# A change to a kernel

A Trainium2 kernel in raw Bass. Each change is traced through the code before it is run; then its result is given, and at the end why.

## The inputs

From the reference program:

~~~python
kernel_name = 'mk_gnn_ffn_d2_gnn_r16_70a71f'
~~~

The reference program's inputs, by name, type and shape:

~~~text
x: float32 [6250, 256]
src: int32 [100000]
dst: int32 [100000]
edge_attr_64: float32 [100000, 64]
L0_gnn_u: float32 [64, 128]
L0_gnn_W1: float32 [448, 512]
L0_gnn_b1: float32 [512]
L0_gnn_W2: float32 [512, 256]
L0_gnn_b2: float32 [256]
L0_ffn_Wr: float32 [256, 8]
L0_ffn_br: float32 [8]
L0_ffn_W1: float32 [8, 256, 512]
L0_ffn_b1: float32 [8, 512]
L0_ffn_W2: float32 [8, 512, 256]
L0_ffn_b2: float32 [8, 256]
L0_ffn_gamma: float32 [256]
L0_ffn_beta: float32 [256]
L1_gnn_W: float32 [256, 256]
L1_ffn_gate_w: float32 [256, 8]
L1_ffn_gate_b: float32 [8]
L1_ffn_w1: float32 [8, 256, 1024]
L1_ffn_b1: float32 [8, 1024]
L1_ffn_w2: float32 [8, 1024, 256]
L1_ffn_b2: float32 [8, 256]
~~~

## The kernel

This version passes the check below. Parts that the changes do not touch are left out, as marked.

~~~python
import concourse.bass as bass
from concourse import mybir
from contextlib import ExitStack
NODES, EDGES, D, DE, DG = 6250, 100000, 256, 64, 128
P = 125
T, ET = NODES // P, EDGES // P
GT = 2
G, N = T // GT, GT * P
EB = 10
B = ET // EB
K = 5
HID0, HID1, HID2 = 512, 512, 1024
E, CAP = 8, 977
SLOTS = 1000
ST = SLOTS // P
# ... lines 16 to 20 left out
CT = 10
# ... lines 22 to 25 left out
XW = D + 4
# ... lines 27 to 29 left out
    def __init__(self, sem=None):
        self.sem, self.base, self.k = sem, 0, 0
# ... lines 32 to 36 left out
def in_turns(eng, steps, body, total, head, tail, unit, first=0):
    per = 0
    for g in range(first, first + head):
        had = steps.value()
        body(g)
        per = steps.value() - had
    start = steps.value()
    with eng.Fori((first + head) // unit, (total - tail) // unit) as i:
        for s in range(unit):
            g = i * unit + s
            steps.base, steps.k = start + (g - first - head) * per, 0
            body(g, s)
            assert steps.k == per
    steps.base, steps.k = start + (total - tail - first - head) * per, 0
    for g in range(total - tail, total):
        body(g)
# ... lines 53 to 59 stand in the diff
        def sb(name, shape, dt=f32):
# ... lines 61 to 66 stand in the diff
        node_sum = [dram(f"node_sum{k}", NODES + P, D) for k in range(K)]
# ... lines 68 to 82 stand in the diff
        src_f = sb("src_f", [P, ET])
        dst_f = sb("dst_f", [P, ET])
        idx_a = sb("idx_a", [P, 2, EB], u32)
        idx_b = sb("idx_b", [P, 2, EB], u32)
        ident = sb("ident", [128, 128])
        before = sb("before", [P, P])
# ... lines 89 to 99 left out
        words = sb("words", [1, MB], i32)
        walk = sb("walk", [T, 6])
        walk_i = sb("walk_i", [T, 1], i32)
# ... lines 103 to 106 left out
        in_order = sb("in_order", [1, 1], i32)
        away = sb("away", [P, 2, EB])
        iota_i = sb("iota_i", [P, P], i32)
# ... lines 110 to 143 left out
        b1E = sb("b1E", [128, 2, 8])
        b2E = sb("b2E", [P, 2, D])
        ps = ctx.enter_context(nc.psum_tensor("ps", [128, 8, 512], f32))
# ... lines 147 to 149 left out
        S, o = cut(big, P, o, 2 * EB * P)
# ... lines 151 to 156 left out
        S = S.rearrange("p (s t q) -> p s t q", s=2, t=EB)
# ... lines 158 to 162 left out
        hi, lo = mid[0:P, 0:ET], mid[0:P, ET:2 * ET]
        hl_i = mid[0:P, 2 * ET:3 * ET].bitcast(i32)
        hl_w = mid[0:P, 3 * ET:4 * ET]
        raw_i = mid[0:100, 4 * ET:4 * ET + 2000].bitcast(i32).rearrange("t (k c p) -> t k c p", k=2, c=8)
        raw_f = hT[0:100, 1, :, :].rearrange("t c n -> t (c n)").rearrange("t (k c p) -> t k c p", k=2, c=8)
        w_at = mid[0:P, 1600:1600 + MB * EB]
        t_at = mid[0:P, 2450:2450 + MB * EB]
        step_i = mid[0:P, 3300:3300 + MB * EB]
        step_ii = hits_i = mid[0:P, 8400:8400 + MB * EB].bitcast(i32)
        sel = mid[0:100, 4150:4150 + 4 * MB * EB].rearrange("t (k q) -> t k q", k=4)
        past = mid[0:T - 1, 7550:7550 + MB * EB]
        hits = [mid[0:P, 8400 + k * MB * EB:8400 + (k + 1) * MB * EB] for k in range(2)]
        agg = mid[0:P, 0:T * DC].rearrange("p (t d) -> p t d", t=T)
        part = mid[0:P, 3250:3250 + (K - 1) * CT * DC].rearrange("p (k t d) -> p k t d", k=K - 1, t=CT)
        wA1e = mid[0:DE, 5850:5850 + HID0]
        wA2 = mid[:, 6362:6362 + 4 * D].rearrange("p (c d) -> p c d", c=4)
        hx = mid[:, 7386:7386 + 2 * 4 * N].rearrange("p (s m n) -> p s m n", s=2, m=4)
        wA1x = mid[:, 7386:7386 + 2 * HID0].rearrange("p (c f) -> p c f", c=2)
        wU = mid[:, 8410:8410 + HID0]
        xnT = big[:, 0:2 * NODES].rearrange("p (c n) -> p c n", c=2)
        wB1 = mid[:, 0:2 * 2 * HID1].rearrange("p (c f) -> p c f", c=2)
        wB2 = mid[:, 2048:2048 + 8 * D].rearrange("p (c d) -> p c d", c=8)
# ... lines 185 to 187 left out
        mg = mid[0:P, 0:2 * EB * D].rearrange("p (s t d) -> p s t d", s=2, t=EB)
        ms = mid[0:P, 2 * EB * D:4 * EB * D].rearrange("p (s t d) -> p s t d", s=2, t=EB)
        acc = big[0:P, T * (XW - D):T * XW].rearrange("p (t d) -> p t d", t=T)
        onto = mid[0:P, 5120:5120 + 2 * EB * P].rearrange("p (s t q) -> p s t q", s=2, t=EB)
        off = mid[0:P, 7620:7620 + EB * P].rearrange("p (t q) -> p t q", t=EB)
        tab = mid[0:P, 0:2 * K * GT * D].rearrange("p (s k t d) -> p s k t d", s=2, k=K, t=GT)
        sent = big[0:P, 0:T * XW].rearrange("p (t d) -> p t d", t=T)
        gate = mid[0:P, 5120:5120 + 12 * T * E].rearrange("p (k q) -> p k q", k=12)
        gate3 = gate.rearrange("p k (t e) -> p k t e", t=T)
        g50 = xg[:, :, :, :].rearrange("p s t d -> p (s t d)")[:, 0:16 * T].rearrange("p (k t) -> p k t", k=16)
        sc_idx = sb("sc_idx", [P, T], u32)
        no_token = away[:, 0, 0:ST]
        out_idx = idx_b[:, :, 0:ST]
# ... lines 201 to 206 stand in the diff
        attr = a["edge_attr_64"].rearrange("(t p) d -> p t d", p=P)
        h_v = h_rows.rearrange("(t p) d -> p t d", p=P)
        ns_v = [t[0:NODES, :].rearrange("(t p) d -> p t d", p=P) for t in node_sum]
        es_v = [t[0:NODES, :].rearrange("(t p) d -> p t d", p=P) for t in edge_sum]
        sx_v = slot_x[0:E * SLOTS, :].rearrange("(e p t) d -> e p t d", e=E, t=ST)
# ... lines 212 to 241 left out
        s_mt = [sem(f"msg_scattered{k}") for k in range(K)]
        s_nt = [sem(f"node_tables_in{i}") for i in range(2)]
        s_nadd = sem("node_tables_added")
        s_v3, s_r3, s_x3, s_x3c, s_t3, s_t3e, s_l3, s_l3e = sem("ln3_var"), sem("ln3_rstd"), sem("ln3_rows"), sem("ln3_rows_kept"), sem("ln3_T_in_psum"), sem("ln3_T_in_sbuf"), sem("gate_in_psum"), sem("gate_in_sbuf")
# ... lines 246 to 255 stand in the diff
            steps = Steps()
            sp.dma_start(raw_i[:, 0], a["src"].rearrange("(c t p) -> t c p", c=8, p=P)).then_inc(s_raw, 16)
            sp.dma_start(raw_i[:, 1], a["dst"].rearrange("(c t p) -> t c p", c=8, p=P)).then_inc(s_raw, 16)
            def load_block(b, s=None):
                s = b % 2 if s is None else s
# ... lines 261 to 265 left out
            in_turns(sp, steps, load_block, AHEAD - 4, 2, 0, 2)
# ... lines 267 to 272 left out
            in_turns(sp, steps, load_block, B, 0, 0, 2, first=AHEAD - 4)
# ... lines 274 to 279 left out
            def load_hidden(g, s=None):
                s = g % 2 if s is None else s
# ... lines 282 to 295 left out
            in_turns(sp, steps, load_hidden, G, 0, 3, 2, first=T // CT + 1)
            sp.wait_ge(s_rid, 1)
            for k in range(2):
# ... lines 299 to 303 left out
                with nc.allow_non_contiguous_dma(reason="a bias as a column"):
# ... lines 305 to 307 left out
            def store_h(g, s=None):
                s = g % 2 if s is None else s
                sp.wait_ge(s_hrow, g + 1)
                sp.dma_start(h_v[:, bass.ds(g * GT, GT), :], hb[:, s]).then_inc(s_hw[s], 16)
            in_turns(sp, steps, store_h, G, 2, 3, 2)
            def load_dst(b, s=None):
                s = b % 2 if s is None else s
# ... lines 315 to 320 left out
            def load_tables(g, s=None):
                s = g % 2 if s is None else s
# ... lines 323 to 326 left out
            with sp.If_eq(sp.to_reg(sp.value_load(in_order[0:1, 0:1], min_val=0, max_val=1)), 0):
                in_turns(sp, steps, load_dst, B, 2, 2, 2)
                for k in range(K):
                    sp.wait_ge(s_mt[k], 16 * EB // K * B)
                in_turns(sp, steps, load_tables, G, 2, 3, 2)
            def store_x3(g, s=None):
                n = bass.ds(g * GT, GT)
                sp.wait_ge(s_v3, g + 1)
                sp.dma_start(out_v[:, n, :], x[:, n, :]).then_inc(s_base, 16)
            in_turns(sp, steps, store_x3, G, 2, 3, 2)
            def load_expert(e, s=None):
                s = e % 2 if s is None else s
                if isinstance(e, int) and e < 2:
                    if e == 0:
# ... lines 341 to 346 stand in the diff
                    sp.dma_start(b1E[:, s], a["L1_ffn_b1"][bass.ds(e, 1)].rearrange("a (c p) -> p (a c)", p=128)).then_inc(s_wE[s], 16)
# ... lines 348 to 354 stand in the diff
            sp.wait_ge(s_base, 16 * G)
            sp.wait_ge(s_zeroed, 16 * SZ)
        @block.scalar
        def _(act):
            steps = Steps()
            act.wait_ge(s_zero, 1)
            z = hT[0:P, 0, :, :].rearrange("p m n -> p (m n)")
# ... lines 362 to 378 left out
            def edge_copy(b, s=None, tiles=0, slots=False):
                s = b % 2 if s is None else s
# ... lines 381 to 384 left out
                act.activation(ma[:, s].rearrange("p (h t) d -> p h (t d)", h=2),
                               ps[0:P, 2 + 2 * s:4 + 2 * s, 0:EB // 2 * DC], ACT.Copy)
                act.activation(idx_a[:, s, :], firsts[:, s], ACT.Copy).then_inc(s_ecp, 1)
# ... lines 388 to 390 left out
                if slots:
                    act.dma_start(sx_z[:, bass.ds(b, 1), :], z[:, 0:4 * XW].unsqueeze(1)).then_inc(s_zeroed, 16)
            in_turns(act, steps, lambda b, s=None: edge_copy(b, s, tiles=2, slots=True), SZ, 2, 0, 2)
            in_turns(act, steps, lambda b, s=None: edge_copy(b, s, tiles=1), T - SZ, 0, 0, 2, first=SZ)
            in_turns(act, steps, edge_copy, AHEAD, 0, 0, 2, first=T - SZ)
# ... lines 396 to 402 left out
            def T0_copy(g, s):
                act.wait_ge(s_t0, g + 1)
                act.activation(xTg[:, s], ps[:, s, 0:2 * N].rearrange("p (c n) -> p c n", c=2), ACT.Copy).then_inc(s_t0e, 1)
            def hidden_x(g, s):
                if not (isinstance(g, int) and g == 0):
                    act.wait_ge(s_hxw, g * 16)
                for m in range(4):
                    act.wait_ge(s_h0, g * 4 + (m + 1))
                    act.activation(hT[:, s, m, :], ps[:, 6 + m % 2, 0:N], ACT.Identity, bias=biasA[:, m:m + 1]).then_inc(s_hx, 1)
                act.wait_ge(s_hx, g * 4 + 4)
                act.dma_start(hid_x[bass.ds(g, 1)].rearrange("a p (m n) -> p (a m) n", m=4), hT[:, s, 0:4, :]).then_inc(s_hxw, 16)
# ... lines 414 to 423 left out
            def aT_copy(g, s):
                act.wait_ge(s_aT, g + 1)
                act.activation(aT[:, s], ps[0:DE, 6, s * N:(s + 1) * N], ACT.Copy).then_inc(s_aTe, 1)
            def hidden(g, s):
                if not (isinstance(g, int) and g < 2):
                    act.wait_ge(s_o0, g - 1)
                for j in range(2):
                    act.wait_ge(s_hadd, g * 2 + (j + 1))
                    act.activation(hT[:, s, 2 * j:2 * j + 2, :], hx[:, s, 2 * j:2 * j + 2, :], ACT.Relu).then_inc(s_h1e, 1)
# ... lines 433 to 438 left out
            def mlp(g, s=None):
                fixed = isinstance(g, int)
# ... lines 441 to 463 left out
            def h_copy(g, s, turns):
                act.wait_ge(s_t2, g + 1)
                act.activation(xTg[:, s], ps[:, s, 0:2 * N].rearrange("p (c n) -> p c n", c=2), ACT.Copy).then_inc(s_t2e, 1)
                act.wait_ge(s_hm, g + 1)
                if not (isinstance(turns, int) and turns == 0):
                    act.wait_ge(s_hw[s], turns * 16)
# ... lines 470 to 472 left out
            def ffn0(g, s, turns):
                fixed = isinstance(g, int)
                if not (fixed and g < 2):
                    act.wait_ge(s_oB, g - 1)
                for m in range(8):
                    act.wait_ge(s_hB, g * 8 + (m + 1))
                    act.activation(hT[:, s, m, :], ps[:, 2 + m % 2, 0:N], ACT.Gelu, bias=bB1[:, m:m + 1]).then_inc(s_hBe, 1)
# ... lines 480 to 489 left out
            def step_select(b, s=None):
                s = b % 2 if s is None else s
                if not (isinstance(b, int) and b < 2):
                    act.wait_ge(s_pair, (b - 1) * (EB // 2))
                act.activation(idx_a[:, s, :], src_at[:, bass.ds(b * EB, EB)], ACT.Copy).then_inc(s_idx, 1)
                if not (isinstance(b, int) and b == 0):
                    act.wait_ge(s_onto, b)
                for i in range(EB):
                    i_ = act.activation(off[:, i, :], lo_iota[:, :], ACT.Abs, bias=not_dst[:, bass.ds(b * EB + i, 1)])
                i_.then_inc(s_offs, 1)
                act.wait_ge(s_offs, b + 1)
                act.activation(onto[:, s], off, ACT.Relu, bias=1.0, scale=-1.0).then_inc(s_onto, 1)
            def msg_copy(b, s=None):
                s = b % 2 if s is None else s
# ... lines 504 to 507 left out
                act.activation(ms[:, s].rearrange("p (h t) d -> p h (t d)", h=5), ps[0:P, 0:5, :], ACT.Copy).then_inc(s_mcp, 1)
            act.wait_ge(s_sched, 1)
            with act.If_eq(act.to_reg(act.value_load(in_order[0:1, 0:1], min_val=0, max_val=1)), 1):
                in_turns(act, steps, step_select, MB, 2, 3, 2)
            with act.Else():
# ... lines 513 to 516 left out
                in_turns(act, steps, msg_copy, B, 2, 2, 2)
                act.wait_ge(s_fzd, 16 * 8 * K)
            def gate_copy(g, s=None):
                s = g % 2 if s is None else s
                act.wait_ge(s_r3, g + 1)
                n = bass.ds(g * GT, GT)
                act.activation(sent[:, n, 0:D], x[:, n, :], ACT.Copy)
                act.activation(sent[:, n, MEAN:MEAN + 1], mv[:, s, :, 0:1], ACT.Copy)
                act.activation(sent[:, n, RSTD:RSTD + 1], rstd[:, s, :].unsqueeze(2), ACT.Copy).then_inc(s_x3c, 1)
                act.wait_ge(s_t3, g + 1)
                act.activation(xTg[:, s], ps[:, s, 0:2 * N].rearrange("p (c n) -> p c n", c=2), ACT.Copy).then_inc(s_t3e, 1)
# ... lines 528 to 559 stand in the diff
            nc.gpsimd.memset(ident[:, :], 0.0).then_inc(s_pool, steps.up())
            nc.gpsimd.memset(not_first[:, :], 0.0).then_inc(s_pool, steps.up())
            nc.gpsimd.memset(before[:, :], 0.0).then_inc(s_pool, steps.up())
            nc.gpsimd.memset(ones[:, :], 1.0).then_inc(s_pool, steps.up())
            nc.gpsimd.memset(neg_half[:, :], -0.5).then_inc(s_pool, steps.up())
# ... lines 565 to 579 left out
            nc.gpsimd.tensor_scalar(spare[:, :], iota_i[:, 0:1], float(NODES), None, ALU.add).then_inc(s_pool, steps.up())
# ... lines 581 to 592 left out
            def edge_scatter(b, s=None):
                s = b % 2 if s is None else s
                pool.wait_ge(s_ecp, b + 1)
                for i in range(EB):
# ... lines 597 to 599 left out
                    pool.nop(nofuse=True)
                    nc.gpsimd.indirect_dma_start(edge_sum[k], bass.IndirectOffsetOnAxis(idx_a[:, s, i:i + 1], 0),
                                                 ma[:, s, i, :], None, compute_op=ALU.add).then_inc(s_tab[k], 16)
            def root(ready, done, n, out_, in_):
                pool.wait_ge(ready, n)
                nc.gpsimd.tensor_tensor(out_, in_, neg_half[:, 0:in_.shape[1]], ALU.pow).then_inc(done, 1)
# ... lines 606 to 612 left out
            def sum_chunk(c):
                rows = agg[:, c * CT:(c + 1) * CT, :]
                pool.wait_ge(s_part, 16 * K * (c + 1))
                for k in range(K - 1):
                    nc.gpsimd.tensor_tensor(rows, rows, part[:, k], ALU.add).then_inc(s_added, 1)
# ... lines 618 to 630 left out
            in_turns(pool, steps, ffn0_roots, G, 2, 3, 2)
            pool.wait_ge(s_hw[0], 16 * ((G + 1) // 2))
            pool.wait_ge(s_hw[1], 16 * (G // 2))
            def step_gather(b, s=None):
                s = b % 2 if s is None else s
# ... lines 636 to 638 left out
                pool.nop(nofuse=True)
                for i in range(EB):
                    nc.gpsimd.indirect_dma_start(mg[:, s, i, :], None, h_rows, bass.IndirectOffsetOnAxis(idx_a[:, s, i:i + 1], 0)).then_inc(s_gk[s], 16)
            def gather(b, s):
# ... lines 643 to 645 left out
                pool.nop(nofuse=True)
                for i in range(EB):
                    nc.gpsimd.indirect_dma_start(mg[:, s, i, :], None, h_rows, bass.IndirectOffsetOnAxis(idx_a[:, s, i:i + 1], 0)).then_inc(s_ga[s], 16)
            def messages(b, s=None):
                s = b % 2 if s is None else s
# ... lines 651 to 653 left out
                for i in range(EB):
# ... lines 655 to 657 left out
                    pool.nop(nofuse=True)
                    nc.gpsimd.indirect_dma_start(node_sum[k], bass.IndirectOffsetOnAxis(idx_b[:, s, i:i + 1], 0),
                                                 ms[:, s, i, :], None, compute_op=ALU.add).then_inc(s_mt[k], 16)
            with pool.If_eq(pool.to_reg(pool.value_load(in_order[0:1, 0:1], min_val=0, max_val=1)), 1):
                in_turns(pool, steps, step_gather, MB, 2, 3, 2)
            with pool.Else():
                pool.wait_ge(s_fzd, 16 * 8 * K)
                gather(0, 0)
                in_turns(pool, steps, messages, B, 2, 2, 2)
            def gate_roots(g, s=None):
                s = g % 2 if s is None else s
                root(s_v3, s_r3, g + 1, rstd[:, s, :], var[:, s, :])
            in_turns(pool, steps, gate_roots, G, 2, 3, 2)
            pool.wait_ge(s_slots, 1)
# ... lines 672 to 687 stand in the diff
            st = Steps(s_dve)
            unsorted = Steps(s_dvf)
            def settle(c=st):
                dve.wait_ge(c.sem, c.value())
            def settle_fixed():
                settle()
                dve.nop(nofuse=True)
            v.memset(hT[:, 0, :, :], 0.0).then_inc(s_zero, 1)
# ... lines 696 to 704 left out
            v.tensor_copy(hi, hl_i).then_inc(s_dve, st.up())
            settle()
            v.scalar_tensor_tensor(lo, hi, -float(P), dst_f[:, :], ALU.mult, ALU.add).then_inc(s_dve, st.up())
            settle()
            for sign, op, bound in ((-1.0, ALU.is_lt, 0.0), (1.0, ALU.is_ge, float(P))):
                v.tensor_scalar(hl_w, lo, bound, sign, op, ALU.mult).then_inc(s_dve, st.up())
                settle()
                v.tensor_tensor(hi, hi, hl_w, ALU.add).then_inc(s_dve, st.up())
                v.scalar_tensor_tensor(lo, hl_w, -float(P), lo, ALU.mult, ALU.add).then_inc(s_dve, st.up())
                settle()
            def rows_to_add(s, col, rows, done, c=st):
# ... lines 716 to 722 left out
                v.tensor_tensor(rows, dup[:, s], col, ALU.add).then_inc(done, 1)
            def by_turns(body, total, c, first_turn=0):
                body(total[0], 0, total[0] // 2 + 1)
                had = c.value()
                body(total[0] + 1, 1, total[0] // 2 + 1)
                per, start = c.value() - had, c.value()
                with dve.Fori(total[0] // 2 + 1, total[1] // 2) as i:
                    for s in range(2):
                        c.base, c.k = start + (i * 2 + s - 2 - total[0]) * per, 0
                        body(i * 2 + s, s, i + 1)
                        assert c.k == per
                c.base, c.k = start + (total[1] - total[0] - 2) * per, 0
            def edge_select(b, s=None, counts=False):
                s = b % 2 if s is None else s
                dve.wait_ge(s_row[s], uses(b, s, 16))
# ... lines 738 to 742 left out
                if counts:
                    two = bass.ds(b * (2 * EB), 2 * EB)
                    v.tensor_tensor(ohh[:, s], hi_iota[:, :].unsqueeze(1).to_broadcast([P, 2 * EB, T]),
                                    hi[:, two].unsqueeze(2).to_broadcast([P, 2 * EB, T]), ALU.is_equal).then_inc(s_dve, st.up())
# ... lines 747 to 783 left out
            v.tensor_tensor(t_at, step_i, w_at, ALU.subtract).then_inc(s_dve, st.up())
# ... lines 785 to 791 left out
            at = w_at[0:1, :].rearrange("a (b k) -> a b k", k=EB)
            ws = hits[1][0:1, 0:MB * (EB - 1)].rearrange("a (b k) -> a b k", k=EB - 1)
            v.tensor_tensor(ws, at[:, :, 1:EB], at[:, :, 0:EB - 1], ALU.subtract).then_inc(s_dve, st.up())
# ... lines 795 to 799 left out
            v.scalar_tensor_tensor(words[:, :], wsum[:, :], 64.0, at[:, :, 0:1].rearrange("a b k -> a (b k)"), ALU.mult, ALU.add).then_inc(s_dve, st.up())
# ... lines 801 to 803 left out
            v.scalar_tensor_tensor(not_dst[:, :].rearrange("p (h q) -> p h q", h=2), w_at.rearrange("p (h q) -> p h q", h=2), float(P),
                                   ps[0:P, 6:8, 0:MB * EB // 2], ALU.mult, ALU.subtract).then_inc(s_dve, st.up())
# ... lines 806 to 841 left out
            def ln_stats(rows, s, stat_, mv_of, var_, ready):
                dve.nop(nofuse=True)
                for t in range(GT):
                    v.bn_stats(stat_[:, s, t, :], rows(t)).then_inc(s_dve, st.up())
# ... lines 846 to 852 left out
            def edge_means(g, s):
# ... lines 854 to 857 left out
                rows = agg[:, bass.ds(g * GT, GT), :]
                v.tensor_scalar(inv[:, s, :], rows[:, :, DE:DC].rearrange("p t a -> p (t a)"), 1.0, None, ALU.max).then_inc(s_dve, st.up())
# ... lines 860 to 862 left out
                v.tensor_tensor(ag[:, s], rows[:, :, 0:DE], inv[:, s, :].unsqueeze(2).to_broadcast([P, GT, DE]), ALU.mult).then_inc(s_a0, 1)
            def add_hidden(g, s):
                dve.wait_ge(s_hxin[s], uses(g, s, 16))
                for j in range(2):
                    half = hx[:, s, 2 * j:2 * j + 2, :]
                    dve.wait_ge(s_h1, g * 2 + (j + 1))
                    v.tensor_tensor(half, half, ps[:, 2 + j, 0:2 * N].rearrange("p (m n) -> p m n", m=2), ALU.add).then_inc(s_hadd, 1)
# ... lines 870 to 878 left out
            def mlp(g, s=None):
                fixed = isinstance(g, int)
# ... lines 881 to 892 left out
                v.tensor_tensor(xs, xs, yb[:, s], ALU.add).then_inc(s_dve, st.up())
# ... lines 894 to 906 left out
            v.tensor_scalar(mean[:, :], mean[:, :], 1.0 / NODES, None, ALU.mult).then_inc(s_mean, 1)
# ... lines 908 to 910 left out
            def less_max(dst, src_, n):
                v.tensor_reduce(rt[:, 9, 6:7], src_, AX, ALU.max).then_inc(s_dve, st.up())
                settle()
                v.tensor_scalar(dst, src_, rt[:, 9, 6:7], None, ALU.subtract).then_inc(s_e1, 1)
                dve.wait_ge(s_e1x, n)
            def over_sum(dst, src_, at):
                v.reciprocal(rt[:, 9, at + 1:at + 2], rt[:, 9, at:at + 1]).then_inc(s_dve, st.up())
                settle()
                v.tensor_scalar(dst, src_, rt[:, 9, at + 1:at + 2], None, ALU.mult).then_inc(s_dve, st.up())
# ... lines 920 to 922 left out
            v.tensor_scalar(rt[:, 6, :], rt[:, 3, :], float(NODES), None, ALU.mult).then_inc(s_dve, st.up())
# ... lines 924 to 935 left out
            v.tensor_scalar(rt[:, 10, 0:2], rt[:, 13, 0:2], rt[:, 13, 0:1], None, ALU.subtract).then_inc(s_e1, 1)
# ... lines 937 to 945 left out
            def ffn0(g, s=None):
                fixed = isinstance(g, int)
# ... lines 948 to 952 left out
                for t in range(GT):
                    v.tensor_scalar(z[:, t, :], x[:, bass.ds(g * GT + t, 1), :].rearrange("p a d -> p (a d)"),
                                    mv1[:, bass.ds(g * GT + t, 1), 0:1].rearrange("p a d -> p (a d)"),
                                    rstd1[:, bass.ds(g * GT + t, 1)], ALU.subtract, ALU.mult).then_inc(s_dve, st.up())
# ... lines 957 to 964 left out
                for t in range(GT):
                    v.tensor_scalar(z[:, t, :], y[:, t, :], mv[:, s, t, 0:1], rstd[:, s, t:t + 1], ALU.subtract, ALU.mult).then_inc(s_dve, st.up())
# ... lines 967 to 1007 left out
            def sum_tables(g, s, turn):
                c = unsorted
                dve.wait_ge(s_nt[s], turn * (16 * K))
                for k in range(1, K):
                    o_ = acc[:, bass.ds(g * GT, GT), :] if k == K - 1 else yb[:, s]
                    v.tensor_tensor(o_, tab[:, s, 0] if k == 1 else yb[:, s], tab[:, s, k], ALU.add).then_inc(
# ... lines 1014 to 1023 left out
            with dve.Else():
                dve.wait_ge(s_hrow, G)
                v.memset(hT[:, 0, :, :], 0.0).then_inc(s_fz, 1)
# ... lines 1027 to 1064 left out
            def tt(o_, i0, i1, op):
                v.tensor_tensor(o_, i0, i1, op).then_inc(s_dve, st.up())
                settle()
            def ts(o_, i0, c1, c2, op0, op1=ALU.bypass):
                v.tensor_scalar(o_, i0, c1, c2, op0, op1).then_inc(s_dve, st.up())
                settle()
            def red(o_, i_, op):
                v.tensor_reduce(o_, i_, AX, op).then_inc(s_dve, st.up())
# ... lines 1073 to 1078 left out
            v.tensor_tensor(gate3[:, 1], gate3[:, 0], per_token(0), ALU.subtract).then_inc(s_ga1, 1)
# ... lines 1080 to 1099 left out
            tt(gate3[:, 9], gate3[:, 9], gate3[:, 7], ALU.subtract)
# ... lines 1101 to 1104 left out
            v.scalar_tensor_tensor(g50[:, 7, :], g50[:, 4, :], float(SLOTS), g50[:, 5, :], ALU.mult, ALU.add).then_inc(s_dve, st.up())
            settle()
            ts(g50[:, 8, :], n_iota[:, :], float(E * SLOTS), None, ALU.add)
            tt(g50[:, 9, :], g50[:, 7, :], g50[:, 8, :], ALU.subtract)
# ... lines 1109 to 1114 stand in the diff
                for t in range(GT):
# ... lines 1116 to 1123 stand in the diff
                    y, r = yb[:, s], nanw
                    if j == 0:
                        token = xe[:, es, :, TOKEN:TOKEN + 1].rearrange("p t a -> p (t a)")
                        v.tensor_scalar(no_token, token, 0.0, float(NODES + 1), ALU.is_equal, ALU.mult).then_inc(s_dve, st.up())
# ... lines 1128 to 1139 stand in the diff
                    settle()
                    for t in range(GT):
                        i_ = v.tensor_scalar(r[:, 1, t, :], r[:, 0, t, :], xe[:, es, GT * j + t, PROB:PROB + 1], None, ALU.mult)
# ... lines 1143 to 1149 stand in the diff
                    settle()
                    v.tensor_tensor(y, r[:, 2], r[:, 0], ALU.add).then_inc(s_dve, st.up())
                    v.scalar_tensor_tensor(r[:, 3], r[:, 1], -FMAX, r[:, 3], ALU.is_ge, ALU.mult).then_inc(s_dve, st.up())
                    settle_fixed()
                    v.copy_predicated(y, r[:, 3].bitcast(u32), r[:, 1]).then_inc(s_dve, st.up())
# ... lines 1155 to 1166 stand in the diff
            mm, tr = nc.tensor.matmul, nc.tensor.transpose
            pe.wait_ge(s_const, 1)
            pe.wait_ge(s_rawf, 1)
            for k in range(2):
# ... lines 1171 to 1173 left out
            def edge_sums(b, s=None, first=False, counts=False, last=False):
                s = b % 2 if s is None else s
                pe.wait_ge(s_esel, b + 1)
                pe.wait_ge(s_va[s], uses(b, s, 16))
                if not first:
                    pe.wait_ge(s_ecp, b - 1)
                for i in range(2 * EB if counts else 0):
                    mm(ps[0:P, 7, 0:T], ohl[:, s, i, :], ohh[:, s, i, :], start=(first and s == 0 and i == 0), stop=(last and s == 1 and i == 2 * EB - 1))
                for i in range(EB):
                    i_ = mm(ps[0:P, 2 + 2 * s + i // 5, (i % 5) * DC:(i % 5 + 1) * DC], S[:, s, i, :], va[:, s, i, :], start=True, stop=True)
# ... lines 1184 to 1186 left out
            in_turns(pe, steps, lambda b, s=None: edge_sums(b, s, counts=True), HB - 2, 0, 0, 2, first=2)
            edge_sums(HB - 2, counts=True, last=True)
            edge_sums(HB - 1, counts=True, last=True)
            edge_sums(HB)
            pe.wait_ge(s_sch, 1)
            mm(ps[0:T, 6, 0:1], cnt[:, :], ones[:, 0:1], start=True, stop=True).then_inc(s_schp, 1)
            pe.wait_ge(s_sch, 2)
            mm(ps[0:T, 6, 1:2], before[0:T, 0:T], walk[:, 0:1], start=True, stop=False)
            mm(ps[0:T, 6, 1:2], ident[0:T, 0:T], walk[:, 0:1], start=False, stop=True).then_inc(s_schp, 1)
            pe.wait_ge(s_sch, 3)
            for h in range(2):
                q = slice(h * MB * EB // 2, (h + 1) * MB * EB // 2)
                i_ = mm(ps[0:P, h, 0:MB * EB // 2], ones[0:T - 1, :], past[:, q], start=True, stop=True)
# ... lines 1200 to 1212 left out
            mm(ps[0:1, 0, 0:1], met[:, :], ones[:, 0:1], start=True, stop=True).then_inc(s_schp, 1)
# ... lines 1214 to 1273 left out
            def mlp(g, s=None):
                fixed = isinstance(g, int)
# ... lines 1276 to 1322 left out
            def ffn0(g, s=None):
                fixed = isinstance(g, int)
# ... lines 1325 to 1358 left out
            def msg_sums(b, s, turns, first=False):
                pe.wait_ge(s_dsel, b + 1)
                pe.wait_ge(s_ga[s], turns * (16 * EB))
# ... lines 1362 to 1367 left out
            with pe.If_eq(pe.to_reg(pe.value_load(in_order[0:1, 0:1], min_val=0, max_val=1)), 1):
                step_sums(0, 0, 1)
                step_sums(1, 1, 1)
                with pe.Fori(1, MB // 2) as i:
# ... lines 1372 to 1375 left out
            with pe.Else():
                msg_sums(0, 0, 1, first=True)
                msg_sums(1, 1, 1)
                with pe.Fori(1, B // 2) as i:
# ... lines 1380 to 1382 left out
            def T3(g, s):
# ... lines 1384 to 1386 left out
                for t in range(GT):
                    for c in range(2):
                        i_ = tr(ps[:, s, c * N + t * P:c * N + (t + 1) * P], xh[:, s, t, c * 128:(c + 1) * 128], ident[0:P, 0:P])
                i_.then_inc(s_t3, 1)
            def gate_mm(g, s=None):
                s = g % 2 if s is None else s
# ... lines 1393 to 1397 left out
                for t in range(GT):
                    for c in range(2):
                        i_ = mm(ps[0:P, 6 + s, t * E:(t + 1) * E], xTg[:, s, c, t * P:(t + 1) * P], gw[:, c, :], start=(c == 0), stop=(c == 1))
                i_.then_inc(s_l3, 1)
            T3(0, 0)
            in_turns(pe, steps, gate_mm, G, 2, 3, 2)
            pe.wait_ge(s_goh, 1)
            mm(ps[0:P, 2, 0:T * E], before[:, :], gate[:, 5, :], start=True, stop=True)
            mm(ps[0:P, 3, 0:T * E], ones[:, :], gate[:, 5, :], start=True, stop=True).then_inc(s_grk, 1)
# ... lines 1407 to 1446 stand in the diff
def kernel(**inputs):
    import numpy as np
    import concourse.bacc as bacc
    from concourse import mybir as mb
# ... lines 1451 to 1453 left out
    for name in _INS:
        v = np.ascontiguousarray(inputs[name])
        arrays[f"in_{name}"] = v
        aps[name] = nc.dram_tensor(f"in_{name}", v.shape, mb.dt.from_np(v.dtype), kind="ExternalInput").ap()
    out = nc.dram_tensor("out_0", (NODES, D), mb.dt.float32, kind="ExternalOutput").ap()
    build(nc, aps, out)
    return run(nc, [arrays], core_ids=[0]).results[0]["out_0"]
~~~

## The check

Each version is built for the chip and then run in the instruction-level simulator with its race detector on. The run must end, and the outputs must be finite and agree with the reference within bounds. A version can fail by a data race, a semaphore race, a deadlock, NaN or inf, wrong values, a read of memory that it has not written, or a refusal by the build. The simulator fills memory that was never written with NaN and refuses most reads of bytes that still belong to an earlier tile. The race detector takes semaphore waits and drains, with what follows from them, as order. Queue order serves between TensorE's matmuls and transposes, except in the row-tile case below; on another engine it does not order a compute instruction's write after an earlier compute instruction's read, whatever the distance. It also counts as data races, when nothing orders them, two engines on one PSUM bank and 32-partition quadrant, reads included; two matmuls from different row tiles of one tiling mode into one bank and quadrant; and two Pool instructions in which different Q7 cores both read or both write the same 16 partitions, the cores being counted from each operand's start partition. A wait on an engine's compute instruction covers its earlier compute instructions. Most reads of SBUF or PSUM bytes last written under another tensor's name are refused, padding included.

## Change 1, to the kernel above

~~~diff
--- before.py
+++ after.py
@@ -53,7 +53,7 @@
 def uses(g, s, each):
     return g * (each // 2) + (each - s * (each // 2))
 def build(nc, a, out):
-    f32, bf16, i32, u32 = mybir.dt.float32, mybir.dt.bfloat16, mybir.dt.int32, mybir.dt.uint32
+    f32, f32r, bf16, i32, u32 = mybir.dt.float32, mybir.dt.float32r, mybir.dt.bfloat16, mybir.dt.int32, mybir.dt.uint32
     ALU, ACT, AX = mybir.AluOpType, mybir.ActivationFunctionType, mybir.AxisListType.X
     ctx = ExitStack()
     with ctx:
@@ -61,6 +61,10 @@
             return ctx.enter_context(nc.sbuf_tensor(name, shape, dt))
         def sem(name):
             return ctx.enter_context(nc.semaphore(name))
+        place = {}
+        def area(name, shape):
+            place[name] = -(-nc.sbuf_base // 32) * 32
+            return sb(name, shape)
         def dram(name, rows, cols):
             return nc.dram_tensor(name, (rows, cols), f32, kind="Internal").ap()
         edge_sum = [dram(f"edge_sum{k}", NODES + P, DC) for k in range(K)]
@@ -68,15 +72,16 @@
         hid_x = nc.dram_tensor("hid_x", (G, 128, 4 * N), f32, kind="Internal").ap()
         h_rows = dram("h_rows", NODES, D)
         slot_x = dram("slot_x", E * SLOTS + NODES, XW)
-        x = sb("x", [P, T, D])
-        big = sb("big", [128, T * XW])
-        mid = sb("mid", [128, 10240])
-        hT = sb("hT", [128, 2, 8, N])
+        x_area = area("x", [128, T * D])
+        x = x_area[0:P, :].rearrange("p (t d) -> p t d", t=T)
+        big = area("big", [128, T * XW])
+        mid = area("mid", [128, 10240])
+        hT = area("hT", [128, 2, 8, N])
         xg = sb("xg", [P, 2, GT, D])
         ag = sb("ag", [P, 2, GT, DE])
         inv = sb("inv", [P, 2, GT])
         xh = sb("xh", [P, 2, GT, D])
-        xTg = sb("xTg", [128, 2, 2, N])
+        xTg = area("xTg", [128, 2, 2, N])
         aT = sb("aT", [DE, 2, N])
         yb = sb("yb", [P, 2, GT, D])
         wk = sb("wk", [P, 2, GT, D])
@@ -201,6 +206,17 @@
         xe = big[0:P, 0:2 * ST * XW].rearrange("p (s t d) -> p s t d", s=2, t=ST)
         w1E = mid[:, 0:2 * 2 * HID2].rearrange("p (s c f) -> p s c f", s=2, c=2)
         w2E = mid[:, 4096:4096 + 2 * 8 * D].rearrange("p (s c d) -> p s c d", s=2, c=8)
+        def over(name, area, at, shape):
+            return nc.alloc_sbuf_tensor_at(name, shape, f32r, offset=place[area] + 4 * at)
+        h_lo = over("h_lo", "x", 0, [128, 2, 8, N])
+        xT_lo = over("xT_lo", "x", 4000, [128, 2, 2, N])
+        h_whole = x_area[:, 5000:5000 + 8 * N].rearrange("p (m n) -> p m n", m=8)
+        w1_hi = [over("w1_hi0", "x", 7000, [128, 2, HID2]), over("w1_hi1", "big", 2 * ST * XW, [128, 2, HID2])]
+        w2_hi = [over("w2_hi0", "x", 7000 + 2 * HID2, [128, 8, D]), over("w2_hi1", "big", 2 * ST * XW + 2 * HID2, [128, 8, D])]
+        w1_lo = over("w1_lo", "mid", 0, [128, 2, 2, HID2])
+        w2_lo = over("w2_lo", "mid", 4096, [128, 2, 8, D])
+        h_hi = over("h_hi", "hT", 0, [128, 2, 8, N])
+        xT_hi = over("xT_hi", "xTg", 0, [128, 2, 2, N])
         nanw = mid[0:P, 8192:8192 + 4 * GT * D].rearrange("p (k t d) -> p k t d", k=4, t=GT)
         x_in = a["x"].rearrange("(t p) d -> p t d", p=P)
         out_v = out.rearrange("(t p) d -> p t d", p=P)
@@ -246,10 +262,17 @@
         s_ga1, s_gexp, s_goh, s_grk, s_slots = sem("gate_args"), sem("gate_exp"), sem("gate_onehot"), sem("gate_ranks"), sem("slots_set")
         s_disp = sem("rows_dispatched")
         s_xe, s_wE = [sem(f"slot_rows_in{i}") for i in range(2)], [sem(f"wE_in{i}") for i in range(2)]
-        s_t5, s_t5e, s_h5, s_h5e, s_o5, s_o5e = sem("slots_T_in_psum"), sem("slots_T_in_sbuf"), sem("ffn1_hidden_in_psum"), sem("ffn1_hidden_in_sbuf"), sem("ffn1_out_in_psum"), sem("ffn1_out_read")
+        s_t5, s_t5hi, s_t5lo = sem("slots_T_in_psum"), sem("slots_T_hi"), sem("slots_T_lo")
+        s_whi, s_wlo, s_h5, s_h5e, s_hhi, s_hlo = sem("wE_hi"), sem("wE_lo"), sem("ffn1_hidden_in_psum"), sem("ffn1_hidden_in_sbuf"), sem("ffn1_hidden_hi"), sem("ffn1_hidden_lo")
+        s_o5, s_o5e = sem("ffn1_out_in_psum"), sem("ffn1_out_read")
         s_xn, s_y5, s_base, s_sc = sem("slot_rows_normalised"), sem("results_set"), sem("x3_written"), [sem(f"results_scattered{i}") for i in range(2)]
         QN = E * ST // GT
         QE = ST // GT
+        HALF = (2, 3, 6, 7)
+        def of_expert(e, es, j):
+            return (e, es, j) if j < QE else (e + 1, 1 - es, j - QE)
+        def weight_piece(k, w1_, w2_):
+            return w1_[:, k, :] if k < 2 else w2_[:, 4 * (k - 2):4 * (k - 1), :]
         block = ctx.enter_context(nc.Block())
         @block.sync
         def _(sp):
@@ -341,6 +364,8 @@
                         sp.wait_ge(s_slots, 1)
                 else:
                     sp.wait_ge(s_y5, (e - 1) * QE)
+                if not (isinstance(e, int) and e == 0):
+                    sp.dma_start(xe[:, s], sx_v[bass.ds(e, 1)].rearrange("a p t d -> p (a t) d")).then_inc(s_xe[s], 16)
                 sp.dma_start(w1E[:, s], a["L1_ffn_w1"][bass.ds(e, 1)].rearrange("a (c p) f -> p (a c) f", p=128)).then_inc(s_wE[s], 16)
                 sp.dma_start(w2E[:, s], a["L1_ffn_w2"][bass.ds(e, 1)].rearrange("a (c p) d -> p (a c) d", p=128)).then_inc(s_wE[s], 16)
                 with nc.allow_non_contiguous_dma(reason="a bias as a column"):
@@ -348,7 +373,7 @@
                 sp.dma_start(b2E[:, s], a["L1_ffn_b2"][bass.ds(e, 1)].rearrange("a d -> (a d)").partition_broadcast(P)).then_inc(s_wE[s], 16)
                 if isinstance(e, int) and e == 0:
                     sp.wait_ge(s_disp, 16 * T)
-                sp.dma_start(xe[:, s], sx_v[bass.ds(e, 1)].rearrange("a p t d -> p (a t) d")).then_inc(s_xe[s], 16)
+                    sp.dma_start(xe[:, s], sx_v[bass.ds(e, 1)].rearrange("a p t d -> p (a t) d")).then_inc(s_xe[s], 16)
             in_turns(sp, steps, load_expert, E, 2, 2, 2)
             for s in range(2):
                 sp.wait_ge(s_sc[s], 16 * GT * QN // 2)
@@ -528,32 +553,49 @@
             in_turns(act, steps, gate_copy, G, 2, 3, 2)
             act.wait_ge(s_ga1, 1)
             act.activation(gate[:, 1, :], gate[:, 1, :], ACT.Exp).then_inc(s_gexp, 1)
-            def T5_copy(q, s):
+            def split_weights(e, es, k):
+                act.activation(weight_piece(k, w1_hi[es], w2_hi[es]), weight_piece(k, w1E[:, es], w2E[:, es]), ACT.Copy).then_inc(s_whi, 1)
+            def T5_hi(q, s):
                 act.wait_ge(s_t5, q + 1)
-                act.activation(xTg[:, s], ps[:, s, 0:2 * N].rearrange("p (c n) -> p c n", c=2), ACT.Copy).then_inc(s_t5e, 1)
+                act.activation(xT_hi[:, s], ps[:, s, 0:2 * N].rearrange("p (c n) -> p c n", c=2), ACT.Copy).then_inc(s_t5hi, 1)
+            def hidden5(q, s, es):
+                fixed = isinstance(q, int)
+                def hi(i):
+                    act.wait_ge(s_h5e, q * 4 + (i + 1))
+                    act.activation(h_hi[:, s, 2 * i:2 * i + 2, :], h_whole[:, 2 * i:2 * i + 2, :], ACT.Copy).then_inc(s_hhi, 1)
+                if not (fixed and q < 2):
+                    act.wait_ge(s_o5, q - 1)
+                for i in range(4):
+                    if not (fixed and q == 0):
+                        act.wait_ge(s_hlo, q * 4 + (i - 3))
+                    act.wait_ge(s_h5, q * 4 + (i + 1))
+                    for m in (2 * i, 2 * i + 1):
+                        i_ = act.activation(h_whole[:, m, :], ps[:, HALF[i], m % 2 * N:(m % 2 + 1) * N], ACT.Relu, bias=b1E[:, es, m:m + 1])
+                    i_.then_inc(s_h5e, 1)
+                    if i:
+                        hi(i - 1)
+                hi(3)
             def expert(e, es=None):
-                fixed = isinstance(e, int)
+                last = isinstance(e, int) and e == E - 1
                 es = e % 2 if es is None else es
-                act.wait_ge(s_wE[es], (e // 2 + 1) * 64 if fixed else wE_turn[0] * 64)
                 for j in range(QE):
                     q, s = e * QE + j, j % 2
-                    if not (fixed and e == E - 1 and j == QE - 1):
-                        T5_copy(q + 1, 1 - s)
-                    if not (fixed and q < 2):
-                        act.wait_ge(s_o5, q - 1)
-                    for m in range(8):
-                        act.wait_ge(s_h5, q * 8 + (m + 1))
-                        act.activation(hT[:, s, m, :], ps[:, 2 + m % 2, 0:N], ACT.Relu, bias=b1E[:, es, m:m + 1]).then_inc(s_h5e, 1)
-            T5_copy(0, 0)
-            wE_turn = [None]
-            expert(0)
-            expert(1)
-            with act.Fori(1, E // 2 - 1) as i:
-                wE_turn[0] = i + 1
-                expert(i * 2, 0)
-                expert(i * 2 + 1, 1)
-            expert(E - 2)
-            expert(E - 1)
+                    if not (last and j >= QE - 2):
+                        T5_hi(q + 2, s)
+                    if not (last and j == QE - 1):
+                        hidden5(q + 1, 1 - s, of_expert(e, es, j + 1)[1])
+                    if j >= 2 and not last:
+                        act.wait_ge(s_wE[1 - es], uses(e + 1, 1 - es, 64))
+                        for k in range(2 * j - 4, 2 * j - 2):
+                            split_weights(e + 1, 1 - es, k)
+            act.wait_ge(s_base, 16 * G)
+            act.wait_ge(s_wE[0], 64)
+            for k in range(4):
+                split_weights(0, 0, k)
+            T5_hi(0, 0)
+            T5_hi(1, 1)
+            hidden5(0, 0, 0)
+            in_turns(act, steps, expert, E, 2, 2, 2)
         @block.gpsimd
         def _(pool):
             steps = Steps()
@@ -672,16 +714,32 @@
             pool.wait_ge(s_x3c, G)
             for t in range(T):
                 nc.gpsimd.indirect_dma_start(slot_x, bass.IndirectOffsetOnAxis(sc_idx[:, t:t + 1], 0), sent[:, t, :], None).then_inc(s_disp, 16)
-            def scatter_results(e, es=None):
+            def hidden_lo(q, s):
+                if not (isinstance(q, int) and q < 2):
+                    pool.wait_ge(s_o5, q - 1)
+                for i in range(4):
+                    m = slice(2 * i, 2 * i + 2)
+                    pool.wait_ge(s_hhi, q * 4 + (i + 1))
+                    nc.gpsimd.tensor_tensor(h_lo[:, s, m, :], h_whole[:, m, :], h_hi[:, s, m, :].bitcast(f32), ALU.subtract).then_inc(s_hlo, 1)
+            def scatter_results(q, es, j):
+                pool.wait_ge(s_y5, q + 1)
+                pool.nop(nofuse=True)
+                for t in range(GT):
+                    nc.gpsimd.indirect_dma_start(out, bass.IndirectOffsetOnAxis(out_idx[:, es, GT * j + t:GT * j + t + 1], 0), yb[:, j % 2, t, :],
+                                                 None, bounds_check=NODES - 1, oob_is_err=False).then_inc(s_sc[j % 2], 16)
+            def expert(e, es=None):
+                fixed = isinstance(e, int)
                 es = e % 2 if es is None else es
                 for j in range(QE):
-                    pool.wait_ge(s_y5, e * QE + (j + 1))
-                    pool.nop(nofuse=True)
-                    for t in range(GT):
-                        nc.gpsimd.indirect_dma_start(out, bass.IndirectOffsetOnAxis(out_idx[:, es, GT * j + t:GT * j + t + 1], 0), yb[:, j % 2, t, :],
-                                                     None, bounds_check=NODES - 1, oob_is_err=False).then_inc(s_sc[j % 2], 16)
+                    q, s = e * QE + j, j % 2
+                    if not (fixed and e == E - 1 and j == QE - 1):
+                        hidden_lo(q + 1, 1 - s)
+                    if not (fixed and q == 0):
+                        scatter_results(q - 1, es if j else 1 - es, j - 1 if j else QE - 1)
             pool.wait_ge(s_base, 16 * G)
-            in_turns(pool, steps, scatter_results, E, 2, 2, 2)
+            hidden_lo(0, 0)
+            in_turns(pool, steps, expert, E, 2, 2, 2)
+            scatter_results(QN - 1, (E - 1) % 2, QE - 1)
         @block.vector
         def _(dve):
             v = nc.vector
@@ -1109,6 +1167,14 @@
             tt(g50[:, 9, :], g50[:, 9, :], g50[:, 6, :], ALU.mult)
             tt(g50[:, 9, :], g50[:, 9, :], g50[:, 8, :], ALU.add)
             v.tensor_copy(sc_idx[:, :], g50[:, 9, :]).then_inc(s_slots, 1)
+            def split_weights(e, es, k):
+                piece = weight_piece(k, w1E[:, es], w2E[:, es])
+                dve.wait_ge(s_whi, e * 4 + (k + 1))
+                v.tensor_tensor(weight_piece(k, w1_lo[:, es], w2_lo[:, es]), piece, weight_piece(k, w1_hi[es], w2_hi[es]).bitcast(f32),
+                                ALU.subtract).then_inc(s_wlo, 1)
+            def T5_lo(q, s):
+                dve.wait_ge(s_t5hi, q + 1)
+                v.tensor_tensor(xT_lo[:, s], ps[:, s, 0:2 * N].rearrange("p (c n) -> p c n", c=2), xT_hi[:, s].bitcast(f32), ALU.subtract).then_inc(s_t5lo, 1)
             def slot_rows(q, s, es, j):
                 if not (isinstance(q, int) and q < 2):
                     dve.wait_ge(s_t5, q - 1)
@@ -1116,8 +1182,9 @@
                     row = xe[:, es, GT * j + t, :]
                     i_ = v.tensor_scalar(xh[:, s, t, :], row[:, 0:D], row[:, MEAN:MEAN + 1], row[:, RSTD:RSTD + 1], ALU.subtract, ALU.mult)
                 i_.then_inc(s_xn, 1)
-            def expert_out(e, es, turns):
+            def expert_out(e, es=None):
                 fixed = isinstance(e, int)
+                es = e % 2 if es is None else es
                 for j in range(QE):
                     s = j % 2
                     q = e * QE + j
@@ -1128,12 +1195,16 @@
                         settle()
                         v.scalar_tensor_tensor(out_idx[:, es, :], token, -1.0, no_token, ALU.add, ALU.add).then_inc(s_dve, st.up())
                         settle()
-                    if j < QE - 2:
-                        slot_rows(q + 2, s, es, j + 2)
-                    elif not (fixed and e == E - 1):
-                        dve.wait_ge(s_xe[1 - es], (turns + es) * 16)
-                        slot_rows(q + 2, s, 1 - es, j + 2 - QE)
-                    dve.wait_ge(s_wE[es], turns * 64)
+                    last = fixed and e == E - 1
+                    if not (last and j >= QE - 2):
+                        T5_lo(q + 2, s)
+                    if not (last and j >= QE - 3):
+                        e3, es3, j3 = of_expert(e, es, j + 3)
+                        dve.wait_ge(s_xe[es3], uses(e3, es3, 16))
+                        slot_rows(q + 3, 1 - s, es3, j3)
+                    if j >= 2 and not last:
+                        for k in range(2 * j - 4, 2 * j - 2):
+                            split_weights(e + 1, 1 - es, k)
                     dve.wait_ge(s_o5, q + 1)
                     v.tensor_tensor(r[:, 0], ps[0:P, 4 + s, :].rearrange("p (t d) -> p t d", t=GT),
                                     b2E[:, es, :].unsqueeze(1).to_broadcast([P, GT, D]), ALU.add).then_inc(s_dve, st.up())
@@ -1143,7 +1214,7 @@
                     i_.then_inc(s_o5e, 1)
                     dve.wait_ge(s_o5e, q + 1)
                     if not (fixed and q < 2):
-                        dve.wait_ge(s_sc[s], 16 * GT * (q // 2) if fixed else (turns - 1) * (16 * GT * QE) + (es * QE + j) // 2 * 16 * GT)
+                        dve.wait_ge(s_sc[s], uses(q, s, 16 * GT) - 16 * GT)
                     v.tensor_scalar(r[:, 2], r[:, 1], FMAX, 1e4, ALU.is_gt, ALU.mult).then_inc(s_dve, st.up())
                     v.tensor_scalar(r[:, 0], r[:, 1], -FMAX, -1e4, ALU.is_lt, ALU.mult).then_inc(s_dve, st.up())
                     v.tensor_scalar(r[:, 3], r[:, 1], FMAX, None, ALU.is_le).then_inc(s_dve, st.up())
@@ -1155,12 +1226,15 @@
                     settle()
                     v.tensor_tensor(y, y, xe[:, es, GT * j:GT * (j + 1), 0:D], ALU.add).then_inc(s_y5, 1)
                     dve.wait_ge(s_y5, q + 1)
+            for k in range(4):
+                split_weights(0, 0, k)
             dve.wait_ge(s_xe[0], 16)
             slot_rows(0, 0, 0, 0)
             slot_rows(1, 1, 0, 1)
-            by_turns(expert_out, (0, E - 2), st)
-            expert_out(E - 2, 0, E // 2)
-            expert_out(E - 1, 1, E // 2)
+            T5_lo(0, 0)
+            T5_lo(1, 1)
+            slot_rows(2, 0, 0, 2)
+            in_turns(dve, st, expert_out, E, 2, 2, 2)
         @block.tensor
         def _(pe):
             steps = Steps()
@@ -1407,40 +1481,55 @@
             def T5(q, s):
                 pe.wait_ge(s_xn, q + 1)
                 if not (isinstance(q, int) and q < 2):
-                    pe.wait_ge(s_t5e, q - 1)
+                    pe.wait_ge(s_t5lo, q - 1)
                 for t in range(GT):
                     for c in range(2):
                         i_ = tr(ps[:, s, c * N + t * P:c * N + (t + 1) * P], xh[:, s, t, c * 128:(c + 1) * 128], ident[0:P, 0:P])
                 i_.then_inc(s_t5, 1)
-            def expert(e, es, turns, last=False):
-                fixed = isinstance(e, int)
-                pe.wait_ge(s_wE[es], turns * 64)
+            def hidden5(q, s, es):
+                pe.wait_ge(s_t5lo, q + 1)
+                for i in range(4):
+                    if not (isinstance(q, int) and q == 0):
+                        pe.wait_ge(s_h5e, q * 4 + (i - 3))
+                    for m in (2 * i, 2 * i + 1):
+                        f = slice(m * 128, (m + 1) * 128)
+                        for c in range(2):
+                            o_ = ps[:, HALF[i], m % 2 * N:(m % 2 + 1) * N]
+                            mm(o_, w1_hi[es][:, c, f], xT_hi[:, s, c, :], start=(c == 0), stop=False)
+                            mm(o_, w1_hi[es][:, c, f], xT_lo[:, s, c, :], start=False, stop=False)
+                            i_ = mm(o_, w1_lo[:, es, c, f], xT_hi[:, s, c, :], start=False, stop=(c == 1))
+                    i_.then_inc(s_h5, 1)
+            def out5(q, s, es):
+                pe.wait_ge(s_hhi, q * 4 + 4)
+                pe.wait_ge(s_hlo, q * 4 + 4)
+                if not (isinstance(q, int) and q < 2):
+                    pe.wait_ge(s_o5e, q - 1)
+                for t in range(GT):
+                    rows, o_ = slice(t * P, (t + 1) * P), ps[0:P, 4 + s, t * D:(t + 1) * D]
+                    for m in range(8):
+                        mm(o_, h_hi[:, s, m, rows], w2_hi[es][:, m, :], start=(m == 0), stop=False)
+                        mm(o_, h_hi[:, s, m, rows], w2_lo[:, es, m, :], start=False, stop=False)
+                        i_ = mm(o_, h_lo[:, s, m, rows], w2_hi[es][:, m, :], start=False, stop=(m == 7))
+                i_.then_inc(s_o5, 1)
+            def expert(e, es=None):
+                last = isinstance(e, int) and e == E - 1
+                es = e % 2 if es is None else es
                 for j in range(QE):
                     q, s = e * QE + j, j % 2
+                    if not (last and j >= QE - 2):
+                        T5(q + 2, s)
                     if not (last and j == QE - 1):
-                        T5(q + 1, 1 - s)
-                    pe.wait_ge(s_t5e, q + 1)
-                    for m in range(8):
-                        if not (fixed and q == 0 and m < 2):
-                            pe.wait_ge(s_h5e, q * 8 + (m - 1))
-                        for c in range(2):
-                            i_ = mm(ps[:, 2 + m % 2, 0:N], w1E[:, es, c, m * 128:(m + 1) * 128], xTg[:, s, c, :], start=(c == 0), stop=(c == 1))
-                        i_.then_inc(s_h5, 1)
-                    pe.wait_ge(s_h5e, q * 8 + 8)
-                    if not (fixed and q < 2):
-                        pe.wait_ge(s_o5e, q - 1)
-                    for t in range(GT):
-                        for m in range(8):
-                            i_ = mm(ps[0:P, 4 + s, t * D:(t + 1) * D], hT[:, s, m, t * P:(t + 1) * P], w2E[:, es, m, :], start=(m == 0), stop=(m == 7))
-                    i_.then_inc(s_o5, 1)
+                        if j == QE - 1:
+                            pe.wait_ge(s_wlo, e * 4 + 6)
+                        hidden5(q + 1, 1 - s, of_expert(e, es, j + 1)[1])
+                    if j == 0:
+                        pe.wait_ge(s_wlo, e * 4 + 4)
+                    out5(q, s, es)
             T5(0, 0)
-            expert(0, 0, 1)
-            expert(1, 1, 1)
-            with pe.Fori(1, E // 2 - 1) as i:
-                expert(i * 2, 0, i + 1)
-                expert(i * 2 + 1, 1, i + 1)
-            expert(E - 2, 0, E // 2)
-            expert(E - 1, 1, E // 2, last=True)
+            T5(1, 1)
+            pe.wait_ge(s_wlo, 2)
+            hidden5(0, 0, 0)
+            in_turns(pe, steps, expert, E, 2, 2, 2)
 _INS = ["x", "src", "dst", "edge_attr_64", "L0_gnn_u", "L0_gnn_W1", "L0_gnn_b1", "L0_gnn_W2", "L0_gnn_b2", "L0_ffn_Wr",
         "L0_ffn_br", "L0_ffn_W1", "L0_ffn_b1", "L0_ffn_W2", "L0_ffn_b2", "L0_ffn_gamma", "L0_ffn_beta", "L1_gnn_W",
         "L1_ffn_gate_w", "L1_ffn_gate_b", "L1_ffn_w1", "L1_ffn_b1", "L1_ffn_w2", "L1_ffn_b2"]
~~~

### Trace

1. Hunks in order.
- The `f32r` dtype is added. `area` records the byte offset of `x`, `big`, `mid`, `hT` and `xTg`. `x` becomes a view of a 128-partition area.
- `over` lays f32r tensors on them: `h_lo`, `xT_lo`, `w1_hi`, `w2_hi`, `w1_lo`, `w2_lo`, `h_hi`, `xT_hi`. `h_whole` stays under the name x.
- Semaphores: `s_t5e` goes; `s_t5hi`, `s_t5lo`, `s_whi`, `s_wlo`, `s_hhi`, `s_hlo` come. `HALF` names banks 2, 3, 6, 7.
- SP: `xe` is loaded before the weights for e > 0.
- ACT: weight split, `T5_hi`, `hidden5`. Pool: `hidden_lo`, and the scatter runs one q late. DVE: weight low parts, `T5_lo`, `slot_rows` three ahead. PE: three f32r products per fp32 product.

2. Do the overlays fit and stay apart? Values: E=8, ST=8, QE=4, QN=32, N=250, XW=260. In x (12800 words): `h_lo` 0–4000, `xT_lo` 4000–5000, `h_whole` 5000–7000, `w1_hi0` 7000–9048, `w2_hi0` 9048–11096. In big (13000): `xe` 0–4160, `w1_hi1` 4160–6208, `w2_hi1` 6208–8256. In mid (10240): lows 0–8192, `nanw` 8192–10240. All fit and are disjoint. Per-partition allocation does not grow.

3. Names. Weights arrive by DMA under mid. ACT reads them as `w1E`/`w2E`, and DVE reads the same piece and writes `w1_lo`/`w2_lo` over exactly those words. PE reads only the low names, and the next DMA rewrites mid first. Pieces k=0..3 are w1 rows 0 and 1 and w2 rows 0:4 and 4:8, so no piece is read under mid after its own overwrite. `h_whole` is written and read under x. `xT_hi` and `h_hi` are written by ACT before any `.bitcast(f32)` read. No name clash appears.

4. Are first writes over x and big ordered? ACT has waited `s_ga1`, which covers DVE's earlier x reads, and then `s_base, 16 * G`, which covers the stores. DVE's `T5_lo` follows `s_whi`, so it inherits both. Pool waits `s_base` and `s_hhi`. `w1_hi1` overlays `sent`, which dispatch reads: ACT waits `s_wE[1]` ≥ 64, and those DMAs follow SP's `s_disp, 16 * T` wait in load 0. That holds.

5. Weight reuse. Load e waits `s_y5, (e - 1) * QE`; for e=2 that is 4, all of expert 0. DVE signals y5 after `s_o5`, so PE has finished the low parts of that half. ACT overwrites `w1_hi[1-es]` at j=2, q=4e+2, after `hidden5(4e+3)` waited `s_o5` ≥ 4e+2, so out5(4e+1) is finished, beyond expert e-1. `uses(e + 1, 1 - es, 64)` gives 64 for expert 1 and 128 for expert 2.

6. DVE lost its `s_wE` wait; is `b2E` covered? DVE waits `s_whi` for that expert, which ACT raises after all 64 of `s_wE`. ACT's bias read for expert e+1 comes at j=3, after its j=2 wait. Closed transitively.

7. Transposes. T5(q+2) waits `s_t5lo` ≥ q+1: DVE has read bank s for q, after ACT did (`s_t5hi`). So ACT and DVE never share the bank at once. `T5_hi(q+2)` overwrites `xT_hi[s]` after T5(q+2), issued behind hidden5(q) on PE, whose matmuls complete in order. `T5_lo(q+2)` inherits that. `slot_rows(q+3)` waits `s_t5` ≥ q+2, i.e. T5(q+1) of the same parity. The first T5(1) has no t5lo wait, but its `s_xn` ≥ 2 comes from DVE after `s_whi`, behind ACT's gate copies.

8. Hidden. PE waits `s_h5e` ≥ 4q+i-3, the same bank's read for q-1. Each bank holds two 250-column groups, 500 of 512. The second group's start clears the bank's bits, but the first has ended by then, and the PSUM page of the Trainium skill says only bits are cleared, not data. ACT rewrites an `h_whole` piece after `s_hlo` ≥ 4q+i-3, which carries its own earlier hi read through `s_hhi`. `h_hi[s]` and `h_lo[s]` wait `s_o5` ≥ q-1, so out5(q-2) is done. Banks 4 and 5 keep `s_o5e`.

9. Can it stall? Start: ACT splits four pieces, DVE follows, slot rows 0 and 1 release T5(0) and T5(1); hi and lo follow, then hidden5(0) needs wlo 2. DVE's `slot_rows(2)` needs t5 ≥ 1, present. Middle, q=4e+2: DVE waits whi(e+1), which ACT raises after hidden5(q+1). That needs t5lo q+2 (DVE at q-1), o5 q, whose out5(q-1) needs o5e q-2, and Pool's hidden_lo(q). Pool's preceding scatter(q-2) needs y5 q-1. None needs DVE past this point of q. PE at j=3 needs wlo 4e+6, given at j=2; at the next j=0 it needs 4(e+1)+4, given at j=3. DVE's scatter wait at q wants scatter(q-2), issued after hidden_lo(q). Last: T5(31) at j=1, hidden5(31) at j=2, out5(31) at j=3, the final scatter(31) outside the loop. No cycle.

10. Loop counts. `in_turns(…, E, 2, 2, 2)` runs Fori 1..3, e=2..5, tail 6 and 7. The DVE st count per expert is the same for 1 and the middle, since splits and slot rows use other semaphores. `uses(q, s, 32) - 32` gives 32 at q=2 and q=3, one earlier scatter. Pool's `out_idx` half for q-1 at j=0 is `1 - es`, slot QE-1. Right.

11. Operand rules. Every matmul pairs f32r with f32r; moving counts are 250 and 256. The stationary slice in out5 has 125 columns, an odd count; the Trainium skill does not state an f32r rule for it. `T5_lo` takes one PSUM tensor and one SBUF. Pool touches only SBUF, and each core keeps its own partitions. Does the split keep precision? hi·hi + hi·lo + lo·hi drops only lo·lo, so values should stay close. An infinity in the hidden rows would make NaN in the subtraction, but the printed lines suggest none.

12. Weighing: nothing found races or stalls. The riskiest new access is ACT's overwrite of `w1_hi[1-es]`, closed by `act.wait_ge(s_o5, q - 1)` inside the preceding hidden5. What remains is a build refusal over f32r operands or `alloc_sbuf_tensor_at` placement, which the printed lines cannot settle. The forecast is a pass.

Verdict before the run: it passes the check (chance of passing: 77 in 100).

### Result

The version passed the check.

## Why change 1 passed

A near version failed with a data race:

~~~text
PsumBankConflict: PSUM bank conflict (core 0): Activation READ(ps) and the earlier PE WRITE(ps) both use PSUM bank 2, partitions 0-31, and nothing orders them: the earlier instruction is PE instruction #4485 and engine Activation is only synchronized with PE instructions through #4479.
Prior Instruction I-11070 :  PE Matmult out=[dt.float32@ps_set+1274:[[4096, 128], [1, 250]]] in=[dt.float32r@xT_hi_58_set+250:[[1000, 128], [1, 250]], dt.float32r@w1_lo_55_set+1152:[[4096, 128], [1, 128]]] start_tensor_calc=False stop_tensor_calc=True tile_size=(128, 128) tile_position=(0, 0)  update:S[ffn1_hidden_in_psum]++1
[cut]
~~~

From that version to this one:

~~~diff
--- before.py
+++ after.py
@@ -569,6 +569,6 @@
                     if not (fixed and q == 0):
                         act.wait_ge(s_hlo, q * 4 + (i - 3))
+                    act.wait_ge(s_h5, q * 4 + (i + 1))
                     for m in (2 * i, 2 * i + 1):
-                        act.wait_ge(s_h5, q * 8 + (m + 1))
                         i_ = act.activation(h_whole[:, m, :], ps[:, HALF[i], m % 2 * N:(m % 2 + 1) * N], ACT.Relu, bias=b1E[:, es, m:m + 1])
                     i_.then_inc(s_h5e, 1)
@@ -1499,5 +1499,5 @@
                             mm(o_, w1_hi[es][:, c, f], xT_lo[:, s, c, :], start=False, stop=False)
                             i_ = mm(o_, w1_lo[:, es, c, f], xT_hi[:, s, c, :], start=False, stop=(c == 1))
-                        i_.then_inc(s_h5, 1)
+                    i_.then_inc(s_h5, 1)
             def out5(q, s, es):
                 pe.wait_ge(s_hhi, q * 4 + 4)
~~~

The easiest place to break is the doubled hidden bank. `HALF[i]` holds two column groups, m = 2i and 2i+1. PE writes both and ACT reads both.

In the near version `i_.then_inc(s_h5, 1)` stood inside the m loop, and ACT waited `q * 8 + (m + 1)` before each half. After m = 0 was signalled, ACT could read the first half while PE wrote the second in the same bank. The message names that pair. `ps` offset 1274 is 2*512 + 250, and `w1_lo` offset 1152 is 1024 + 128: m = 1, c = 1. Each m takes six matmuls, so the ordered #4479 ends m = 0 and the unordered #4485 ends m = 1.

Here PE increments once after both groups, and `act.wait_ge(s_h5, q * 4 + (i + 1))` precedes both reads. In the other direction, PE waits `s_h5e` at `q * 4 + (i - 3)`, the previous q's read of that bank.

The deciding rule, from the check's text and the message, is that two engines on one bank and quadrant need an order even at disjoint columns. The PSUM page of the Trainium skill agrees: disjoint columns of a bank and quadrant still collide, with error 1004. The near version on a chip: not run.

The trace in hindsight. The forecast was right. Step 8 came closest: it counted `s_h5e` ≥ 4q+i-3 and saw two 250-column groups per bank. It never quoted the `s_h5` wait, so the direction that failed in the near version, ACT reading while PE fills the other half, stayed unclosed.

One false place, step 9: "Pool's preceding scatter(q-2) needs y5 q-1". Pool issues `hidden_lo(q)` in the trip of q-1; the scatter before it is q-3, needing `s_y5` ≥ q-2. The finding of no cycle stands.

Step 11 left f32r with 125 stationary columns open, and step 12 the placement; the pass settles both for the build. Step 11's remark on infinities was a guess. Step 4 leaned on partly unprinted `s_ga1` history.

To carry over. When a change packs two matmul groups into one PSUM bank and quadrant that another engine drains, check that the reader's first read waits for the last write to that bank and quadrant, not only for its own columns, or that the second group's writes wait for that first read, and that the next writes wait for both reads.
